# A change to a kernel

A Trainium2 kernel in raw Bass. Each change is traced through the code before it is run; then its result is given, and at the end why.

## The inputs

The reference program's inputs, by name, type and shape:

~~~text
x: float32 [16, 256, 512]
ctx_1024: float32 [16, 256, 512]
mask_Bx1x1xS2_if1: int32 [16, 1, 1, 256]
mask_BxS2_bk0: bool [16, 256]
L0_xattn_Wv: float32 [512, 512]
L0_xattn_bv: float32 [512]
L0_xattn_Wk: float32 [512, 512]
L0_xattn_bk: float32 [512]
L0_xattn_Wq: float32 [512, 512]
L0_xattn_bq: float32 [512]
L0_xattn_Wo: float32 [512, 512]
L0_xattn_bo: float32 [512]
L0_ffn_w_gate: float32 [2048, 512]
L0_ffn_w_up: float32 [2048, 512]
L0_ffn_w_down: float32 [512, 2048]
L1_xattn_ln_g: float32 [512]
L1_xattn_ln_b: float32 [512]
L1_xattn_Wq: float32 [512, 512]
L1_xattn_Wkv: float32 [512, 1024]
L1_xattn_Wo: float32 [512, 512]
L1_ffn_w_gate: float32 [8, 512]
L1_ffn_w1: float32 [8, 512, 256]
L1_ffn_w2: float32 [8, 256, 512]
L1_ffn_w3: float32 [8, 512, 256]
L1_ffn_sw1: float32 [512, 512]
L1_ffn_sw2: float32 [512, 512]
L1_ffn_sw3: float32 [512, 512]
L1_ffn_expert_bias: float32 [8]
~~~

## The kernel

This version passes the check below. Parts that the changes do not touch are left out, as marked.

~~~python
import concourse.bass as bass
from concourse import mybir
from contextlib import ExitStack
import math
F32 = mybir.dt.float32
F32R = mybir.dt.float32r
BF16 = mybir.dt.bfloat16
U32 = mybir.dt.uint32
ALU = mybir.AluOpType
ACT = mybir.ActivationFunctionType
AX = mybir.AxisListType
P = 128
BATCH, SEQ, DIM = 16, 256, 512
TOK = BATCH * SEQ
KC = DIM // P
QT = SEQ // P
EPS = 1e-5
BIG = 3.0e38
HI, LO = 0, 1
TERMS = ((HI, HI), (LO, HI), (HI, LO))
def wait_for(engine, semaphore, count):
    if not isinstance(count, int) or count > 0:
        engine.wait_ge(semaphore, count)
def wait_apart(engine, semaphore, count):
    if not isinstance(count, int) or count > 0:
        engine.wait_ge(semaphore, count)
        engine.nop(nofuse=True)
class Element:
# ... lines 29 to 33 left out
    def has(self, k):
        return not isinstance(self.n, int) or self.n + k < self.count
    def dma(self):
        return self.index * 16 + 16
def run_elements(engine, count, iteration, ahead=2, group=2, cut=None):
# ... lines 39 to 51 left out
def clear_semaphores(nc, sems):
    nums = sorted(s.num for s in sems)
    at = 0
    while at < len(nums):
        end = at + 1
        while end < len(nums) and nums[end] == nums[end - 1] + 1:
            end += 1
        nc.gpsimd.sem_clear(range(nums[at], nums[end - 1] + 1))
        at = end
def rows_of(t, el, tiles=QT):
    return t[bass.ts(el.n, tiles * P), :].rearrange("(t p) d -> p t d", p=P)
KB = 1024
# ... lines 64 to 68 left out
class UnitOrder:
# ... lines 70 to 79 left out
    def bank(self, u, el):
        if isinstance(el.n, int) and el.n == 0 and u not in self.behind:
            return self.prologue.index(u) % 2
        return self.iteration.index(u) % 2
    def count(self, kinds, u, el):
        def upto(n):
            return sum(v[0] in kinds for v, _ in self.order[:self.place[u, n] + 1])
        if isinstance(el.n, int):
# ... lines 88 to 90 left out
    def before_in_bank(self, u, el):
        n = el.n if isinstance(el.n, int) else self.MIDDLE
# ... lines 93 to 96 left out
def attention_phase(nc, ctx, banks, tag, heads, x_in, ctx_in, mask_in, mask_value, x_out, w_views, q_bias, k_bias,
# ... lines 98 to 102 left out
    QUADS = heads // 4
# ... lines 104 to 107 left out
    def sb(name, at, shape, dt=F32):
        return nc.alloc_sbuf_tensor_at(f"{tag}_{name}", shape, dt, offset=SB_BASE + at)
    smalls = [places["smalls"] * KB]
    def small(name, shape, dt=F32):
        at = smalls[0]
        smalls[0] += (math.prod(shape[1:]) * 4 + 31) // 32 * 32
        return sb(name, at, shape, dt)
# ... lines 115 to 123 left out
    qT = [placed(f"qT{i}", [P, 2, KC, SEQ], F32R) for i in range(2)]
    kT = [placed(f"kT{i}", [P, 2, KC, SEQ], F32R) for i in range(2)]
    xnT = placed("xnT", [P, 2, KC, SEQ], F32R)
    cT = placed("cT", [P, 2, KC, SEQ], F32R)
    cT_odd = [placed(f"cT_odd{part}", [P, KC, SEQ], F32R) for part in (HI, LO)] if prior else None
    xn = placed("xn", [P, QT, DIM])
    probs = placed("probs", [P, 4, 2, QT, SEQ])
    pT = placed("pT", [P, 2, hpg, QT, SEQ])
# ... lines 132 to 134 left out
    oT = [placed(f"oT{i}", [P, 2, KC, SEQ], F32R) for i in range(OT_SETS)]
    oT_last = None if prior else sb("oT_last", 52 * KB, [P, 2, KC, SEQ], F32R)
    mraw = placed("mraw", [P, 2, SEQ], mask_in.dtype)
    mbias = placed("mbias", [P, 2, SEQ])
    bo_row = None if out_bias is None else placed("bo_row", [P, DIM])
    ident = small("ident", [P, P])
    cols = small("cols", [P, 6, KC])
    BQ, BK, BV, GAIN, LBIAS = range(5)
# ... lines 143 to 162 left out
    s_bank, x_bank, pt_bank, o_bank = banks[0:4], banks[4:6], banks[6], banks[7]
    w_loaded = [sem(f"w_loaded{i}") for i in range(4)]
    (cols_loaded, ident_zero, consts_ready, w_gained, w_hi, w_lo, qbias_step, qbias_mm, cols_ready,
# ... lines 166 to 168 left out
     pt_done, even_out, odd_out, pv_done, othi_done, otlo_done, out_done) = [sem(s) for s in (
# ... lines 170 to 173 left out
         "pt_done even_out odd_out pv_done othi_done otlo_done out_done").split()]
# ... lines 175 to 186 left out
    BEHIND = ("o0", "o1")
    POOL_NORMS_EVEN = QUADS == 4
    ROWS_FIRST = "tx0" if QUADS == 2 else None
    def finished(parts):
        return [u.rstrip("b") for u in parts if u[-1] != "a"]
    UNITS = [u for quad in SLOTS for parts in quad for u in finished(parts)]
    ALL, SPLIT = "tvkqo", "tkq"
    PROLOGUE = ["tc0", "tc1", "tx0", "tx1", "k0", "k1", "q0", "v0", "v1", "q1"]
    if prior:
        PROLOGUE = ["tx0", "k0", "tx1", "q0", "v0", "k1", "q1", "v1"]
    units = UnitOrder(PROLOGUE, UNITS, BEHIND, batches)
    NCOLS = sum(b is not None for b in (q_bias, k_bias, v_bias, ln_gain, ln_bias, out_bias))
    def last_batch(el):
        return isinstance(el.n, int) and el.n == batches - 1
    def quads_left(el, q):
        return (el.n - batches) * QUADS + q if isinstance(el.n, int) and el.n >= batches - 2 else None
    def filled(el):
        return QUADS == 4 and last_batch(el)
    def turned_out(el):
        return oT_last if filled(el) else oT[el.par % OT_SETS]
    def bank_of(el, u):
        if u in BEHIND and last_batch(el):
            return {"o0": s_bank[0], "o1": s_bank[1] if QUADS == 4 else pt_bank}[u]
        if u == "o1" and filled(el.plus(1)):
            return x_bank[0]
# ... lines 212 to 218 stand in the diff
    def exists(el, u):
        n = el.n
        return not isinstance(n, int) or 0 <= n + units.offset(u) < batches
    def has_before(el):
        return not isinstance(el.n, int) or el.n > 0
    def rows_first(el):
        return has_before(el) and exists(el, ROWS_FIRST)
    def next_quad(el, q):
        return (el, q + 1) if q + 1 < QUADS else (el.plus(1), 0)
# ... lines 228 to 235 stand in the diff
        bias = {"q": BQ, "k": BK}[u[0]]
        if (q_bias is None and not normed_twice) if u[0] == "q" else k_bias is None:
            bias = None
        return [2 * int(u[1]), 2 * int(u[1]) + 1], bias
    def slot_of(q, h):
        return 2 * (q % 2) + h // 2
    last = Element(0, batches - 1, batches)
    context_from = "v1" if prior else "tc1"
    but_one = Element(0, batches - 2, batches)
    gone = {"x": (xn_ready, batches * QT), "context": (x_done, units.count(ALL, context_from, last)),
            "even context": (x_done, units.count(ALL, context_from, but_one)),
            "xn": (x_done, units.count(ALL, "tx1", last)), "wv": (x_done, units.count(ALL, "v1", last)),
            "wk": (x_done, units.count(ALL, "k1", last)), "wq": (x_done, units.count(ALL, "q1", last)),
            "even q, k": (s_done, (batches - 1) * QUADS * S_SETS), "odd q, k": (s_done, batches * QUADS * S_SETS),
            "scores": (ttr_done, batches * heads * QT), "probs": (pt_done, batches * heads),
            "pT": (pv_done, batches * QUADS), "o_bank": (otlo_done, batches * QUADS),
            "values": (v_done, batches * QT), "work banks": (out_done, (batches - 1) * QT),
            "second work bank": (out_done, (batches - 1) * QT - 1),
            "first scores bank": (out_done, batches * QT - 1), "all": (out_done, batches * QT)}
    made = {"rows": stored, "context": (kept_stored, batches * 32)}
    def turned_context(el, part):
        return cT_odd[part][:] if prior and el.par == 1 else cT[:, part]
    def load_weight(sp, name, half=None):
# ... lines 259 to 263 left out
    def load_columns(sp):
        for n, b in enumerate((q_bias, k_bias, v_bias, ln_gain, ln_bias)):
            if b is not None:
                sp.dma_start(cols[:, n, :], b.rearrange("(k p) -> p k", p=P),
# ... lines 268 to 273 left out
    def load_masks(sp):
        for par in range(2):
            sp.dma_start(mraw[:, par], mask_in[par:par + 1, :].broadcast_to([P, SEQ])).then_inc(m_loaded[par], 16)
    def load_kept(sp, el):
        if not isinstance(el.n, int) or el.n > 1:
# ... lines 279 to 295 left out
    def sync_beside(sp, tile):
        if tile == 29:
            sp.wait_ge(*prior.gone["x"])
            sp.wait_ge(prior.made["rows"][0], 16)
            sp.wait_ge(prior.made["rows"][1], 16)
            load_first(sp, xbuf[0][:], x_in, 0, x_loaded)
    def sync_behind(sp):
        sp.wait_ge(*prior.gone["hidden"])
        sp.wait_ge(prior.made["rows"][0], 32)
        sp.wait_ge(prior.made["rows"][1], 32)
# ... lines 306 to 308 left out
    def sync(sp, beside=None):
# ... lines 310 to 314 left out
        def load(el):
            xs, cs = rows_of(x_in, el), None if prior else rows_of(ctx_in, el)
            ms = mask_in[bass.ds(el.n, 1), :].broadcast_to([P, SEQ])
# ... lines 318 to 345 left out
        else:
            for par in range(2):
                sp.wait_ge(*prior.made["all rows"][par])
            load_kept(sp, Element(0, 1, batches))
        def iteration(el):
            if el.has(2):
                load(el.plus(2))
            if beside and last_batch(el.plus(1)):
                beside.sync_first(sp)
            nxt, prev = el.plus(1), el.plus(-1)
            if has_before(el):
                store(prev)
            if el.has(1):
                rs = rows_of(x_in, nxt)
                if has_before(el):
# ... lines 361 to 366 left out
            if beside and last_batch(el.plus(1)):
# ... lines 368 to 383 left out
    def normalise(pool, el):
# ... lines 385 to 390 left out
        if not isinstance(el.n, int) or el.n > 0:
# ... lines 392 to 407 left out
    def query_bias_rows(pool, step):
# ... lines 409 to 411 left out
        if step < 2:
            for k in (2 * step, 2 * step + 1):
                nc.gpsimd.tensor_scalar(bias_rows[:, k], stage_q[:, k * DIM:(k + 1) * DIM], cols[:, LBIAS, k:k + 1], 0.0,
# ... lines 415 to 417 left out
        to, add = ((0, 1), (2, 3), (0, 2))[step - 2]
# ... lines 419 to 476 left out
    def bias_column(act):
        act.wait_ge(qbias_mm, 1)
        nc.scalar.activation(cols[:, BQ], s_bank[0][:, 0:KC], ACT.Copy, scale=-2.0).then_inc(cols_ready, 1)
    def hi_of_weight(act, name):
# ... lines 481 to 484 left out
        nc.scalar.activation(w[:, HI].rearrange("p k n -> p (k n)"), stage, ACT.Copy).then_inc(w_hi, 1)
# ... lines 486 to 489 left out
    def hi_of(act, el, u):
# ... lines 491 to 495 left out
        if u[0] == "v":
            nc.scalar.activation(vb[:, el.par, t], src[:], ACT.Copy).then_inc(v_done, 1)
        elif u[0] == "t":
# ... lines 499 to 501 left out
            nc.scalar.activation(dst[:, HI, :, t * P:(t + 1) * P],
                                 src[:].rearrange("p (k n) -> p k n", k=KC), ACT.Copy) \
                .then_inc(hi_done, 1)
        else:
            dst = {"q": qT, "k": kT}[u[0]]
            fs, bias = feature_rows(u)
            if bias is None:
                nc.scalar.activation(dst[el.par][:, HI, fs[0]:fs[0] + 2].rearrange("p f n -> p (f n)"),
                                     src[:], ACT.Copy).then_inc(hi_done, 1)
            else:
                for m, f in enumerate(fs):
                    last = nc.scalar.activation(dst[el.par][:, HI, f], src[:, m * SEQ:(m + 1) * SEQ],
                                                ACT.Identity, bias=cols[:, bias, f:f + 1])
                last.then_inc(hi_done, 1)
    def gain_weight(act):
# ... lines 517 to 520 left out
        for k in range(KC):
            rows = stage[:, k * DIM:(k + 1) * DIM]
            nc.scalar.activation(rows, rows, ACT.Identity, scale=cols[:, GAIN, k:k + 1]).then_inc(w_gained, 1)
# ... lines 524 to 527 left out
            if tile == 13:
                bias_column(act)
            hi_of_weight(act, MADE[tile - 10])
    def scalar_units(act, part):
        for u in PROLOGUE[:1] if part == 0 else PROLOGUE[1:3]:
            hi_of(act, Element(0, 0, batches), u)
    def scalar(act, beside=None):
        def hi_of_slot(el, q, j):
            for u in finished(SLOTS[q][j]):
                if exists(el, u) and not (u == ROWS_FIRST and rows_first(el)):
                    hi_of(act, owner(el, u), u)
            if beside and QUADS == 2 and quads_left(el, q):
                beside.scalar_slot(act, quads_left(el, q), j)
        def exps(el, q, h):
            s = slot_of(q, h)
            for t in range(QT):
                act.wait_ge(ttr_done, (el.n * heads + 4 * q + h) * QT + t + 1)
                pr = probs[:, s, h % 2, t]
                nc.scalar.activation(pr, pr, ACT.Exp, bias=negm[:, s, h % 2, t:t + 1], scale=-1.0,
                                     accum_out=ssum[:, s, QT * (h % 2) + t:QT * (h % 2) + t + 1]) \
                    .then_inc(exp_done, 1)
        def probs_out(el, q, j):
            h = 4 * q + j
            act.wait_ge(pt_done, el.n * heads + h + 1)
# ... lines 552 to 566 stand in the diff
            hi_of(act, start, "v0")
            exps(start, 0, 0)
            exps(start, 0, 1)
            hi_of(act, start, "k1")
            exps(start, 0, 2)
            exps(start, 0, 3)
            hi_of(act, start, "q1")
            hi_of(act, start, "v1")
        else:
            hi_of(act, start, "tc0")
            hi_of(act, start, "tc1")
            hi_of_weight(act, "Wk")
            hi_of(act, start, "tx0")
            hi_of(act, start, "tx1")
            hi_of_weight(act, "Wq")
            hi_of(act, start, "k0")
            hi_of_weight(act, "Wv")
            hi_of(act, start, "k1")
            hi_of(act, start, "q0")
            hi_of_weight(act, "Wo")
            hi_of(act, start, "v0")
            exps(start, 0, 0)
            exps(start, 0, 1)
            hi_of(act, start, "v1")
# ... lines 591 to 593 left out
        def quad_of_16(el, q):
# ... lines 595 to 602 left out
            probs_out(el, q, 1)
# ... lines 604 to 611 left out
            probs_out(el, q, 3)
# ... lines 613 to 619 left out
        def quad_of_8(el, q):
# ... lines 621 to 630 left out
            probs_out(el, q, 1)
            if q == 0 and more:
                exps(ne, nq, 1)
            if last_batch(el):
# ... lines 635 to 637 left out
            if not last_batch(el):
# ... lines 639 to 642 left out
            probs_out(el, q, 3)
# ... lines 644 to 650 left out
        attn_hi(Element(0, batches - 1, batches), QUADS - 1)
    def lo_of_weight(dve, name, piece=None):
        n, _, stage, w = WEIGHTS[name]
        hi, lo = (w[:, part].rearrange("p k n -> p (k n)") for part in (HI, LO))
        cut = slice(0, KC * DIM) if piece is None else slice(piece * DIM, (piece + 1) * DIM)
        dve.wait_ge(w_hi, n + 1)
        last = nc.vector.tensor_tensor(lo[:, cut], stage[:, cut], hi[:, cut].bitcast(F32), ALU.subtract)
# ... lines 658 to 685 left out
    def lo_of(dve, el, u):
# ... lines 687 to 694 left out
        if u[0] == "t":
            dst = {"c": cT, "x": xnT}[u[1]]
            cut = slice(t * P, (t + 1) * P)
            nc.vector.tensor_tensor(dst[:, LO, :, cut], src[:].rearrange("p (k n) -> p k n", k=KC),
                                    dst[:, HI, :, cut].bitcast(F32), ALU.subtract).then_inc(lo_done, 1)
            return
        dst = {"q": qT, "k": kT}[u[0]]
        fs, bias = feature_rows(u)
        if bias is None:
            hi, lo = (dst[el.par][:, part, fs[0]:fs[0] + 2].rearrange("p f n -> p (f n)")
                      for part in (HI, LO))
            nc.vector.tensor_tensor(lo, src[:], hi.bitcast(F32), ALU.subtract).then_inc(lo_done, 1)
        else:
            for m, f in enumerate(fs):
                last = nc.vector.scalar_tensor_tensor(
                    dst[el.par][:, LO, f], src[:, m * SEQ:(m + 1) * SEQ], cols[:, bias, f:f + 1],
                    dst[el.par][:, HI, f].bitcast(F32), ALU.add, ALU.subtract)
# ... lines 712 to 722 left out
    def vector(dve, beside=None):
        def scores_out(el, q, h):
            s = slot_of(q, h)
            wait_apart(dve, s_done, (el.n * QUADS + q) * S_SETS + h * S_SETS // 4 + 1)
            for t in range(QT):
                nc.vector.tensor_tensor_reduce(
                    out=probs[:, s, h % 2, t], in0=s_bank[h][:, t * SEQ:(t + 1) * SEQ],
                    in1=mbias[:, el.par], scale=-sm_scale, scalar=BIG, op0=ALU.add, op1=ALU.min,
                    accum_out=negm[:, s, h % 2, t:t + 1]).then_inc(ttr_done, 1)
        def probs_out(el, q, j):
            h = 4 * q + j
            dve.wait_ge(pt_done, el.n * heads + h + 1)
            nc.vector.tensor_copy(pT[:, (h // hpg) % 2, h % hpg].rearrange("p t n -> p (t n)"), pt_bank[:]) \
                .then_inc(even_out, 1)
        def recip(el, q, m):
            s, pair = slot_of(q, 2 * m), el.n * pairs + 2 * q + m
            dve.wait_ge(exp_done, (pair + 1) * 2 * QT)
            nc.vector.reciprocal(rinv[:, s], ssum[:, s]).then_inc(recip_done, 1)
            if POOL_NORMS_EVEN:
                return
            dve.wait_ge(recip_done, pair + 1)
            for t in range(QT):
                pr = probs[:, s, 0, t]
                last = nc.vector.tensor_scalar(pr, pr, rinv[:, s, t:t + 1], None, ALU.mult)
            last.then_inc(even_normed, 1)
        def lo_of_slot(el, q, j):
            for u in finished(SLOTS[q][j]):
                if exists(el, u) and not (u == ROWS_FIRST and rows_first(el)):
                    lo_of(dve, owner(el, u), u)
# ... lines 752 to 768 stand in the diff
            for h in range(4):
                scores_out(start, 0, h)
            recip(start, 0, 0)
            lo_of(dve, start, "k1")
            row_stats(dve, Element(0, 1, batches))
            recip(start, 0, 1)
            lo_of(dve, start, "q1")
        else:
            row_stats(dve, start)
            lo_of(dve, start, "tc0")
            lo_of(dve, start, "tc1")
            lo_of_weight(dve, "Wk")
            lo_of(dve, start, "tx0")
            lo_of(dve, start, "tx1")
            lo_of_weight(dve, "Wq")
            lo_of(dve, start, "k0")
            lo_of(dve, start, "k1")
            lo_of_weight(dve, "Wv")
            lo_of(dve, start, "q0")
            mask_bias(dve, start)
            lo_of_weight(dve, "Wo")
            dve.wait_ge(mbias_ready, 1)
            for h in range(4):
                scores_out(start, 0, h)
            recip(start, 0, 0)
            row_stats(dve, Element(0, 1, batches))
            lo_of(dve, start, "q1")
        def lows_of_slot_behind(el, q, j):
            pe_el, pq = (el, q - 1) if q > 0 else (el.plus(-1), QUADS - 1)
            if q > 0 or has_before(el):
                for u in finished(SLOTS[pq][j]):
                    if exists(pe_el, u) and not (j == 2 and u[0] == "o") and not (u == "o1" and filled(el)):
                        lo_of(dve, owner(pe_el, u), u)
# ... lines 802 to 808 stand in the diff
            if q == 2 and filled(el):
                rows_out(dve, but_one, 1)
            lows_of_slot_behind(el, q, 2)
            if q == 1:
# ... lines 813 to 818 stand in the diff
                scores_out(ne, nq, 1)
            attn_lo_before(el, q)
            lo_of_slot(el, q, 0)
            if more:
                scores_out(ne, nq, 2)
            probs_out(el, q, 2)
            if more:
                recip(ne, nq, 0)
            lo_of_slot(el, q, 1)
            for u in finished(SLOTS[q][2]):
                if u[0] == "o" and exists(el, u):
                    lo_of(dve, owner(el, u), u)
            if more:
                scores_out(ne, nq, 3)
            if q == 1 and el.has(1):
                mask_bias(dve, el.plus(1))
            if q == 1 and el.has(2):
                row_stats(dve, el.plus(2))
        def quad_of_8(el, q):
            ne, nq = next_quad(el, q)
            more = nq > 0 or el.has(1)
            if q > 0:
                lo_of_slot(el, q - 1, 3)
            elif has_before(el):
# ... lines 843 to 849 left out
            probs_out(el, q, 0)
# ... lines 851 to 859 left out
            if last_batch(el):
# ... lines 861 to 863 left out
            probs_out(el, q, 2)
            if not last_batch(el):
# ... lines 866 to 879 left out
        last = Element(0, batches - 1, batches)
        attn_lo(last, QUADS - 1)
# ... lines 882 to 895 left out
    def bank_free(pe, el, u):
        if u in BEHIND and last_batch(el):
            if QUADS == 4:
                pe.wait_ge(ttr_done, (batches * heads - 3 + int(u[1])) * QT)
            elif u == "o0":
# ... lines 901 to 906 left out
        if u == "o1" and filled(el.plus(1)):
            v, ve = "k1", last
        if v is None:
            if prior:
                pe.wait_ge(*prior.gone["gate bank" if u == "tx0" else "up bank"])
# ... lines 912 to 923 left out
    def use(pe, el, u, ks=None):
# ... lines 925 to 938 left out
        elif u[0] in "vo":
# ... lines 940 to 942 left out
            for k in halves:
                if u[0] == "o" and t == 0:
                    pe.wait_ge(otlo_done, quads_upto(el, k // GPQ))
# ... lines 946 to 950 left out
        else:
# ... lines 952 to 956 left out
            for m, f in enumerate(feature_rows(u)[0]):
                if part == "ab"[1 - m]:
                    continue
                for k in range(KC):
                    for a, b in TERMS:
                        last = nc.tensor.matmul(dst[:, m * SEQ:(m + 1) * SEQ],
# ... lines 963 to 977 left out
    def tensor(pe, beside=None):
# ... lines 979 to 983 left out
        def scores(el, q):
            pe.wait_ge(lo_done, units.count(SPLIT, quad_needs(q), el))
            wait_for(pe, ttr_done, (el.n * QUADS + q) * 4 * QT)
            def products(t, hs):
                for a, b in TERMS:
                    for h in hs:
                        f = (4 * q + h) // hpg
                        r = slice((h % hpg) * hd, (h % hpg + 1) * hd)
                        last = nc.tensor.matmul(
                            s_bank[h][:, t * SEQ:(t + 1) * SEQ],
                            qT[el.par][r, a, f, t * P:(t + 1) * P], kT[el.par][r, b, f],
                            start=((a, b) == TERMS[0]), stop=((a, b) == TERMS[-1]))
                return last
            for n in range(S_SETS):
                for t in range(QT):
                    last = products(t, range(n * hpg, (n + 1) * hpg))
                last.then_inc(s_done, 1)
        def transpose_probs(el, q, j):
            p, m, s = 2 * q + j // 2, j % 2, slot_of(q, j)
            pe.wait_ge(odd_normed if m else even_normed, el.n * pairs + p + 1)
            wait_for(pe, even_out if m else odd_out, el.n * pairs + p + m)
            for kt in range(QT):
                for t in range(QT):
                    last = nc.tensor.transpose(pt_bank[:, kt * SEQ + t * P:kt * SEQ + (t + 1) * P],
                                               probs[:, s, m, t, kt * P:(kt + 1) * P], ident[:])
            last.then_inc(pt_done, 1)
        def probs_v(el, q):
# ... lines 1011 to 1030 stand in the diff
            pe.wait_ge(*prior.gone["all"])
            scores(Element(0, 0, batches), 0)
            for u in PROLOGUE[5:]:
                use(pe, Element(0, 0, batches), u)
        else:
            pe.wait_ge(consts_ready, 2)
            needs = {"k0": "Wk", "q0": "Wq", "v0": "Wv"}
            for u in PROLOGUE[:8]:
                if u in needs:
                    pe.wait_ge(w_lo, WEIGHTS[needs[u]][0] + 1)
                use(pe, Element(0, 0, batches), u)
            scores(Element(0, 0, batches), 0)
            for u in PROLOGUE[8:]:
                use(pe, Element(0, 0, batches), u)
            pe.wait_ge(w_lo, WEIGHTS["Wo"][0] + 1)
        def fill(el, q, j):
            for u, ks in LAST_FILL.get((q, j), ()):
                if u == "gate":
                    beside.first_gate(pe, ks)
                elif u == "up":
                    beside.first_up(pe, ks)
                elif u.startswith("before "):
                    use(pe, el.plus(-1), u[7:], ks)
                else:
                    use(pe, el, u, ks)
        def iteration(el):
            for q in range(QUADS):
                ne, nq = next_quad(el, q)
# ... lines 1059 to 1070 stand in the diff
                        if nq > 0 or el.has(1):
                            scores(ne, nq)
                        if beside and beside.totals_at(el, q):
                            beside.tensor_totals_read(pe)
                        probs_v_before(el, q)
                    if beside and QUADS == 2 and quads_left(el, q):
                        beside.tensor_ahead(pe, quads_left(el, q), j)
                    if filled(el):
                        fill(el, q, j)
                        continue
                    use_slot(el, q, j)
                    if beside and QUADS == 2 and quads_left(el, q):
                        beside.tensor_beside(pe, quads_left(el, q), j)
        run_elements(pe, batches, iteration, ahead=AHEAD, cut=CUT)
        last = Element(0, batches - 1, batches)
        probs_v(last, QUADS - 1)
        if QUADS == 4:
            for u in BEHIND:
                use(pe, last, u, (2,))
            if beside:
                beside.first_gate(pe, 3)
                beside.first_up(pe, 3)
            for u in BEHIND:
                use(pe, last, u, (3,))
# ... lines 1095 to 1108 left out
def ternary_ffn_phase(nc, ctx, banks, tag, x_in, x_out, w_gate, w_up, w_down, prior, tiles=TOK // P):
# ... lines 1110 to 1116 left out
    SCALES_AT = 5
    BLOCKS_AT = 6
    def sb(name, at, shape, dt=F32):
        return nc.alloc_sbuf_tensor_at(f"{tag}_{name}", shape, dt, offset=SB_BASE + at)
# ... lines 1121 to 1125 left out
    def small(name, shape, dt=F32):
        at = smalls[0]
        smalls[0] += (math.prod(shape[1:]) * (4 if dt == F32 else 2) + 31) // 32 * 32
        return sb(name, at, shape, dt)
# ... lines 1130 to 1133 left out
    at = iter((0, 4, 12, 28, 44, 52, 60))
    resb = sb("resb", next(at) * KB, [P, 2, DIM])
    gate = sb("gate", next(at) * KB, [P, 4, DIM])
    hid = sb("hid", next(at) * KB, [P, 2, inner])
    hround = sb("hround", next(at) * KB, [P, 2, inner])
    hq = sb("hq", next(at) * KB, [P, 2, inner], BF16)
    hqT = sb("hqT", next(at) * KB, [P, 2, IK, P], BF16)
    xqT = sb("xqT", next(at) * KB, [P, 2, KC, P], BF16)
# ... lines 1142 to 1167 left out
    gate_turned, up_turned, down_turned = [[sem(f"{w}_turned{half}") for half in range(2)] for w in ("gate", "up", "down")]
# ... lines 1169 to 1172 left out
    sum_bank = banks[7][:, SEQ:]
# ... lines 1174 to 1184 left out
    def rows(t, el):
# ... lines 1186 to 1191 left out
        return (xfirst if el.n in (0, 1) else xbuf)[:, el.par]
    def load_x(sp, el):
        src = rows(x_in, el)
        wait_apart(sp, xn_ready, el.n - 1)
        sp.dma_start(x_rows(el), src).then_inc(x_loaded[el.par], 16)
    def turn_weight(sp, n, i):
        rows_at = slice(i * inner // TURNS, (i + 1) * inner // TURNS)
        sp.dma_start_transpose((wg, wu)[n][:, :, rows_at], tern_rows[n][rows_at]) \
          .then_inc((gate_turned, up_turned)[n][i // (TURNS // 2)], 16)
    def turn_down(sp, i):
        k = IK // TURNS
        sp.dma_start_transpose(wd[:, k * i:k * i + k], tern_down[:, k * i * P:(k * i + k) * P]) \
          .then_inc(down_turned[i // (TURNS // 2)], 16)
    def turn_x(sp, el):
        wait_apart(sp, u_done, (el.n - 1) * NC)
        wait_apart(sp, xq_ready, el.n + 1)
        sp.dma_start_transpose(xqT[:, el.par], xq[:, el.par]).then_inc(tx_out[el.par], 16)
    SUMS = {(0, 1): 0, (0, 2): 1, (0, 3): 2, (5, 0): PIECES - 1}
    def summed_at(el, quad):
        if isinstance(el.n, int) and not 1 <= el.n <= 4:
            return SUMS.get((el.n, quad))
        if el.late or quad == 1:
            return None
        return 3 * el.n + (0, None, 1, 2)[quad]
    def block_at(el, quad):
        if el.late or (isinstance(el.n, int) and BLOCKS_AT <= el.n < BLOCKS_AT + PIECES // 2):
# ... lines 1218 to 1224 stand in the diff
            sp.dma_start(part[:, n], views[n][bass.ts(i, P), :]).then_inc(s_loaded, 16)
    def load_gate(sp, i):
        sp.dma_start(part[:, 0], views[0][bass.ts(i, P), :]).then_inc(gate_loaded, 16)
    def load_others(sp, i):
        for n in (1, 2):
            sp.dma_start(part[:, n], views[n][bass.ts(i, P), :]).then_inc(others_loaded, 16)
    def sync_sums(sp, el):
        for quad in range(4):
            i, b = summed_at(el, quad), block_at(el, quad)
            if i is not None:
                wait_apart(sp, w_abs, i + 1)
                if not isinstance(i, int) or i + 1 < PIECES:
                    load_sums(sp, i + 1)
                else:
                    load_others(sp, 0)
                    load_gate(sp, 0)
            if b is not None and quad % 2 == 0:
                wait_apart(sp, others_integer, b + 1)
                sp.dma_start(tern_rows[1:3, bass.ts(b, P)].rearrange("n p d -> p n d"), tern[:, 1:3]).then_inc(others_free, 16)
                if not isinstance(b, int) or b + 1 < PIECES:
                    load_others(sp, b + 1)
            elif b is not None:
                wait_apart(sp, gate_integer, b + 1)
                sp.dma_start(tern_rows[0, bass.ts(b, P)], tern[:, 0]).then_inc(gate_free, 16)
                if not isinstance(b, int) or b + 1 < PIECES:
                    load_gate(sp, b + 1)
    def sync_first(sp):
        sp.wait_ge(gate_free, (PIECES + 1) * 16)
        sp.wait_ge(others_free, (PIECES + 1) * 16)
        sp.wait_ge(prior.made["rows"][0], 16)
        for el in first[:2]:
# ... lines 1256 to 1258 left out
        for el in first[:2]:
# ... lines 1260 to 1266 left out
    def sync_behind(sp):
        sp.wait_ge(prior.made["rows"][1], 16)
# ... lines 1269 to 1273 left out
    gone = {"x": (xn_ready, tiles), "xn": (xq_ready, tiles), "hidden": (h_round, tiles * HALVES), "even hidden": (h_round, (tiles - 1) * HALVES),
            "gates": (h_done, tiles * NC),
            "gate bank": (silu_done, tiles * NC), "up bank": (h_done, tiles * NC), "all": (out_done, tiles)}
    made = {"rows": stored, "all rows": [(s, tiles // 2 * 16) for s in stored], "context": prior.made["context"]}
# ... lines 1278 to 1280 left out
    def half_of_tile(half):
        return slice(half * HK * P, (half + 1) * HK * P)
    def number(el):
        return el.n if isinstance(el.n, int) else None
    def sync(sp, beside=None):
        def load_res(el):
            src, prev = rows(x_in, el), el.plus(-2)
# ... lines 1288 to 1296 left out
        def iteration(el):
            if beside and number(el):
                beside.sync_beside(sp, el.n)
            if el.n == tiles - 8:
                for stores in prior.made["rows"]:
# ... lines 1302 to 1314 left out
            dst = rows(x_out, el)
# ... lines 1316 to 1363 left out
    def quantise_x(pool, el):
# ... lines 1365 to 1368 left out
        if not isinstance(el.n, int) or el.n > 1:
# ... lines 1370 to 1372 left out
    def gpsimd(pool, beside=None):
        def round_h(el):
            wait_apart(pool, hmax_step, el.n * 2 + 2)
            for half in range(HALVES):
                cut = half_of_tile(half)
                if not isinstance(el.n, int) or el.n > 1:
# ... lines 1379 to 1393 left out
    def scalar_chunk(act, el, quad):
# ... lines 1395 to 1397 left out
        if quad % 2 == 0:
            wait_apart(act, others_rounded, 2 * b + 2)
            wait_apart(act, others_free, 16 * b + 16)
            nc.scalar.activation(tern[:, 1:3].rearrange("p n d -> p (n d)"), part[:, 1:3].rearrange("p n d -> p (n d)"),
                                 ACT.Sign, bias=-MAGIC).then_inc(others_integer, 1)
        else:
            wait_apart(act, gate_rounded, b + 1)
            wait_apart(act, gate_free, 16 * b + 16)
            nc.scalar.activation(tern[:, 0], part[:, 0], ACT.Sign, bias=-MAGIC).then_inc(gate_integer, 1)
# ... lines 1407 to 1411 left out
    def silus(act, el, cs):
        for c in cs:
# ... lines 1414 to 1417 left out
            nc.scalar.activation(gate[:, c % 4], g_bank[c % 2][:], ACT.Silu, scale=xs[:, el.par, 0:1]) \
# ... lines 1419 to 1421 left out
    def scalar(act, beside=None):
        silus(act, first[0], [2, 3])
        silus(act, first[1], [0, 1])
        def integers_h(el, half):
            act.wait_ge(h_round, el.n * HALVES + half + 1)
            if not isinstance(el.n, int) or el.n > 1:
                act.wait_ge(th_out[half][el.par], el.plus(-2).dma())
            cut = half_of_tile(half)
            nc.scalar.activation(hq[:, el.par, cut], hround[:, el.par, cut], ACT.Copy, bias=-MAGIC).then_inc(hq_ready, 1)
# ... lines 1431 to 1450 left out
    def vector_scales(dve, el, quad):
        if isinstance(el.n, int) and (el.n, quad) == (SCALES_AT, 1):
# ... lines 1453 to 1482 left out
        elif quad in (-7, -6):
# ... lines 1484 to 1488 left out
    def hidden(dve, el, cs=range(NC), steady=True):
# ... lines 1490 to 1496 left out
        for c in cs:
            dve.wait_ge(u_done, el.n * NC + c + 1)
            dve.wait_ge(silu_done, el.n * NC + c + 1)
            nc.vector.scalar_tensor_tensor(hid[:, el.par, c * DIM:(c + 1) * DIM], u_bank[c % 2][:],
                                           xs[:, el.par, 1:2], gate[:, c % 4], ALU.mult, ALU.mult) \
# ... lines 1502 to 1605 left out
def routed_ffn_phase(nc, ctx, banks, tag, x_in, out, w_gate, w1, w2, w3, sw1, sw2, sw3, expert_bias, prior, spent, cleared,
                     tiles=TOK // P):
    EXPERTS, HID = w1.shape[0], w1.shape[2]
# ... lines 1609 to 1616 left out
    def sb(name, at, shape, dt=F32):
        return nc.alloc_sbuf_tensor_at(f"{tag}_{name}", shape, dt, offset=SB_BASE + at)
# ... lines 1619 to 1622 left out
    def row_of_smalls(start):
        at = [start]
        def small(name, shape, dt=F32):
            here = at[0]
            at[0] += (math.prod(shape[1:]) * 4 + 31) // 32 * 32
            return sb(name, here, shape, dt)
        return small
    sw = [sb(n, at * KB, [P, 2, KC, DIM], F32R) for n, at in (("s1", 64), ("s3", 132), ("s2", 116))]
    raw = [[sb(f"raw{n}_{half}", at * KB, [P, 2, DIM]) for half, at in enumerate(places)]
           for n, places in enumerate(((12, 188), (16, 195), (0, 60)))]
    raw_gate = sb("raw_gate", 96 * KB, [P, DIM])
    xnT = [sb(f"xnT{i}", at * KB, [P, 2, KC, WIDE], F32R) for i, at in enumerate((80, 44))]
    hidT = [sb(f"hidT{i}", at * KB, [P, 2, KC, WIDE], F32R) for i, at in enumerate((28, 180))]
    EH = EXPERTS // 2
    ew13 = [[sb(f"{n}_{h}", at * KB, [P, EH, KC, HID]) for h, at in enumerate((0, 164))] for n in ("ew1", "ew3")]
    ew2 = [sb(f"ew2_{h}", at * KB, [P, EH, HK, DIM]) for h, at in enumerate((0, 164))]
# ... lines 1639 to 1644 left out
    onehot = [sb(f"onehot{i}", at * KB, [P, 4, P], F32R) for i, at in enumerate((60, 62, 203, 205, 94))]
# ... lines 1646 to 1676 left out
    lower_e, before = [small(n, [P, EXPERTS, EXPERTS]) for n in ("lower_e", "before")]
# ... lines 1678 to 1702 left out
    last = Element(LAST // 2, LAST % 2, groups)
# ... lines 1704 to 1710 left out
    def number(g):
        return g.n if isinstance(g.n, int) else None
    def before_last(g):
        return number(g) == LAST - 1
    def has_before(g):
        return number(g) != 0
# ... lines 1717 to 1720 left out
    def last_order():
        units = [(u, f) for f in range(KC) for u in ("gate", "up", "down before")] + [("down", t) for t in range(TILES)]
# ... lines 1723 to 1747 left out
    def sync_beside(sp):
# ... lines 1749 to 1755 left out
        for par in range(2):
            sp.wait_ge(prior.made["rows"][par], 16)
# ... lines 1758 to 1763 left out
    def sync(sp):
# ... lines 1765 to 1769 left out
        def load_r(g, h):
            src = half_rows(x_in, g, h)
            if has_before(g):
# ... lines 1773 to 1784 left out
        def iteration(g):
            for h in range(2):
                if has_before(g):
# ... lines 1788 to 1840 left out
    def gpsimd(pool):
        def lo_h(g, f):
            wait_apart(pool, h_hi, g.n * KC + f + 1)
            nc.gpsimd.tensor_tensor(hidT[g.par][:, LO, f], hid[:, f % 2], hidT[g.par][:, HI, f].bitcast(F32),
                                    ALU.subtract).then_inc(h_lo, 1)
# ... lines 1846 to 1872 left out
        def iteration(g):
            if number(g) == LAST:
                pool.wait_ge(u_done, LAST * KC)
                nc.gpsimd.memset(hsumT[:], 0.0).then_inc(zeros_again, 1)
                for u, i, half in last_order():
                    if u == "slot" and is_step(i):
                        rows_hi(i)
                    elif u == "up" and half == 1:
# ... lines 1881 to 1889 left out
    def hi_x(act, g, t):
        act.wait_ge(tx_done, g.n * TILES + t + 1)
        nc.scalar.activation(xnT[g.par][:, HI, :, t * P:(t + 1) * P],
                             t_bank[t][:].rearrange("p (k n) -> p k n", k=KC), ACT.Copy).then_inc(tx_hi, 1)
    def scalar_slot(act, quad, j):
        for i in TURNED.get((quad, j), ()):
# ... lines 1896 to 1899 left out
            nc.scalar.activation(sw[n][:, HI, k], turn_bank(i)[:], ACT.Copy).then_inc(w_hi, 1)
# ... lines 1901 to 1904 left out
    def scalar(act):
# ... lines 1906 to 1909 left out
        def hi_h(g, f):
# ... lines 1911 to 1913 left out
            nc.scalar.activation(hidT[g.par][:, HI, f], hid[:, f % 2], ACT.Copy).then_inc(h_hi, 1)
        def logits_out(g):
            act.wait_ge(lT_done, g.n + 1)
            wait_for(act, lg_done, g.n)
            nc.scalar.activation(logitsT[:], l_bank[0:64, :], ACT.Copy).then_inc(lT_out, 1)
# ... lines 1919 to 1921 left out
        def turned_onehot(i):
            wait_for(act, ab_done, 4 * (i - 1))
            act.wait_ge(ohT_done, i + 1)
            nc.scalar.activation(onehotT[:, i % 2], ohT_bank[:], ACT.Copy).then_inc(ohT_out, 1)
# ... lines 1926 to 1932 left out
        def iteration(g):
            if number(g) == LAST:
                for u, i, half in last_order():
# ... lines 1936 to 1940 left out
                    elif u == "gate" and half == 1:
                        silu(g, i)
                    elif u == "up" and half == 1:
                        hi_h(g, i)
                    elif u == "end" and i == 0:
                        act.wait_ge(hsumT_done, 1)
                        act.wait_ge(zeros_again, 1)
                        for half in range(2):
                            nc.scalar.activation(
                                hsumT[:, :, 4 * half:4 * half + 4, 0:EXPERTS],
                                l_bank[:, 0:HK * P].rearrange("p (k c b n) -> p k c b n", k=HK, c=4, b=2)
                                [:, :, :, 0, half * EXPERTS:(half + 1) * EXPERTS], ACT.Copy).then_inc(hsumT_ready, 1)
                    elif u == "end" and i == 1:
                        act.wait_ge(fourths_done, 1)
                        nc.scalar.activation(fourths[:], ab_bank[0][:], ACT.Copy).then_inc(fourths_out, 1)
# ... lines 1956 to 1972 left out
            if number(g) == 0:
                act.wait_ge(table_done, 1)
                nc.scalar.activation(table[:], l_bank[:, 0:HID], ACT.Copy).then_inc(table_hi, 1)
# ... lines 1976 to 1986 left out
    def lo_x(dve, g, t):
        dve.wait_ge(tx_hi, g.n * TILES + t + 1)
        part = xnT[g.par][:, :, :, t * P:(t + 1) * P]
        nc.vector.tensor_tensor(part[:, LO], t_bank[t][:].rearrange("p (k n) -> p k n", k=KC), part[:, HI].bitcast(F32),
                        ALU.subtract).then_inc(tx_lo, 1)
    def vector_slot(dve, quad, j):
        for i in TURNED.get((quad, j), ()):
            n, k = turns[i]
            dve.wait_ge(w_hi, i + 1)
            nc.vector.tensor_tensor(sw[n][:, LO, k], turn_bank(i)[:], sw[n][:, HI, k].bitcast(F32), ALU.subtract) \
                .then_inc(w_lo, 1)
        if (quad, j) == (-1, 1):
# ... lines 1999 to 2003 left out
            nc.vector.tensor_tensor(gateT[:, :, LO, 0:EXPERTS], gate_in, gateT[:, :, HI, 0:EXPERTS].bitcast(F32),
                                    ALU.subtract).then_inc(gate_split, 1)
# ... lines 2006 to 2014 left out
    def vector_behind(dve):
# ... lines 2016 to 2018 left out
        for at in (EXPERTS, 3 * EXPERTS):
            ins = nc.vector.tensor_copy(xT_first[:, :, at:at + EXPERTS],
# ... lines 2021 to 2023 left out
    def vector(dve):
# ... lines 2025 to 2060 left out
        def route_scores(g):
# ... lines 2062 to 2067 left out
            V.tensor_tensor(expo[:], lg[:], over_experts(top[:]), ALU.subtract).then_inc(shifted, 1)
# ... lines 2069 to 2101 left out
        def runs():
# ... lines 2103 to 2106 left out
            step(None, V.tensor_tensor(before[:], l_bank[:, 0:EXPERTS].unsqueeze(1).broadcast_to([P, EXPERTS, EXPERTS]),
                                       lower_e[:], ALU.mult))
            step(None, V.reduce_sum(run_start[:], before[:], AX.X))
# ... lines 2110 to 2120 left out
        def rows_lo(i):
            for j in range(4):
                dve.wait_ge(hrow_hi, 4 * i + j + 1)
                V.scalar_tensor_tensor(hrow[:, i % 2, j, HID:2 * HID], act_a[:, i % 2, j],
                                       weight[:, 2 * i + j // 2, j % 2:j % 2 + 1], hrow[:, i % 2, j, 0:HID].bitcast(F32),
                                       ALU.mult, ALU.subtract).then_inc(hrow_lo, 1)
# ... lines 2127 to 2137 left out
        def iteration(g):
            if number(g) == LAST:
                for u, i, half in last_order():
# ... lines 2141 to 2145 left out
                    elif u == "up" and half == 1:
                        hidden(g, i)
                    elif u == "down before" and half == 1:
# ... lines 2149 to 2160 left out
            for f in range(KC):
# ... lines 2162 to 2174 left out
                if has_before(g):
# ... lines 2176 to 2210 left out
        if (quad, j) in ((-2, 3), (-1, 0)):
# ... lines 2212 to 2238 left out
        if (quad, j) in ROWS_TURNED:
# ... lines 2240 to 2245 left out
    def tensor(pe):
# ... lines 2247 to 2262 left out
        def gate(g, f, ks):
# ... lines 2264 to 2268 left out
        def up(g, f, ks):
# ... lines 2270 to 2293 left out
        def expert_rows(n):
# ... lines 2295 to 2299 left out
            for h in range(2):
                window = slice(EXPERTS - h * EXPERTS, 5 * EXPERTS - h * EXPERTS)
# ... lines 2302 to 2347 left out
        pe.wait_ge(*prior.gone["o_bank"])
        logits_turned(first[0])
        def iteration(g):
            every = range(KC)
            if number(g) == LAST:
                for u, i, half in last_order():
                    ks = every[2 * half:2 * half + 2]
                    if u == "gate":
                        gate(g, i, ks)
                    elif u == "up":
                        up(g, i, ks)
                    elif u == "down before":
# ... lines 2360 to 2372 left out
            for f in range(KC):
                gate(g, f, every)
# ... lines 2375 to 2382 left out
                up(g, f, every)
                if f == 1:
                    logits(g.plus(1))
                if has_before(g):
# ... lines 2387 to 2403 left out
def decoder_kernel(nc, x, ctx_1024, mask_if, mask_bk, a_wv, a_bv, a_wk, a_bk, a_wq, a_bq, a_wo, a_bo, f_gate, f_up, f_down,
                   c_gain, c_bias, c_wq, c_wkv, c_wo, m_gate, m_w1, m_w2, m_w3, m_sw1, m_sw2, m_sw3, m_bias, out):
    def rows(t):
# ... lines 2407 to 2409 left out
    x_rows, ctx_rows, out_rows = rows(x), rows(ctx_1024), rows(out)
    kept = nc.dram_tensor("kept", (2 * BATCH, P, KC, SEQ), F32, kind="Internal").ap()
# ... lines 2412 to 2418 left out
    with ExitStack() as ctx:
        banks = [ctx.enter_context(nc.psum_tensor(f"bank{i}", [P, 512], F32)) for i in range(8)]
# ... lines 2421 to 2466 left out
def kernel(**inputs):
# ... lines 2468 to 2476 left out
    args.append(nc.dram_tensor("out_0_dram", (BATCH, SEQ, DIM), F32, kind="ExternalOutput").ap())
    decoder_kernel(nc, *args)
    return run_bass_kernel_spmd(nc, [arrays], core_ids=[0]).results[0]["out_0_dram"]
~~~

## The check

Each version is built for the chip and then run in the instruction-level simulator with its race detector on. The run must end, and the outputs must be finite and agree with the reference within bounds. A version can fail by a data race, a semaphore race, a deadlock, NaN or inf, wrong values, a read of memory that it has not written, or a refusal by the build. The simulator fills memory that was never written with NaN and refuses most reads of bytes that still belong to an earlier tile.

## Change 1, to the kernel above

~~~diff
--- before.py
+++ after.py
@@ -212,7 +212,7 @@
         return x_bank[units.bank(u, el)]
     LAST_FILL = {(0, 1): [("before o0", (0, 1))], (0, 2): [("before o0", (2, 3))], (0, 3): [("before o1", (0,))],
                  (1, 1): [("before o1", (1,))], (1, 2): [("before o1", (2,))], (1, 3): [("before o1", (3,)), ("gate", 0)],
-                 (2, 1): [("o0", (0,)), ("o1", (0,))], (2, 2): [("up", 0)], (2, 3): [("gate", 1)],
+                 (2, 1): [("up", 0)], (2, 2): [("o0", (0,)), ("o1", (0,))], (2, 3): [("gate", 1)],
                  (3, 0): [("o0", (1,)), ("o1", (1,))], (3, 1): [("up", 1)], (3, 2): [("gate", 2)], (3, 3): [("up", 2)]}
     def owner(el, u):
         return el.plus(units.offset(u))
@@ -228,8 +228,23 @@
     def quad_needs(q):
         return "q" + str(q // 2 if QUADS == 4 else q)
     GPQ = GROUPS // QUADS
+    def scores_lead(q):
+        return QUADS == 2 or q % 2 == 0
     def quad_before(el, q):
         return (el, q - 1) if q > 0 else (el.plus(-1), QUADS - 1)
+    def quads_behind(el, q):
+        if QUADS == 2 or last_batch(el) and q == QUADS - 1:
+            return [quad_before(el, q)] if q > 0 or has_before(el) else []
+        if q % 2 or q == 0 and not has_before(el):
+            return []
+        pe, pq = quad_before(el, q)
+        return [(pe, pq - 1), (pe, pq)]
+    def burst_of(el, q):
+        apart = QUADS == 2 or last_batch(el) and q >= QUADS - 2
+        return (q, q) if apart else (q // 2 * 2, q // 2 * 2 + 1)
+    def attn_columns(q):
+        at = q % 2 * SEQ if QUADS == 4 else 0
+        return slice(at, at + GPQ * SEQ)
     def quads_upto(el, q):
         return el.n * QUADS + q + 1
     def feature_rows(u):
@@ -552,15 +567,15 @@
             nc.scalar.activation(pT[:, (h // hpg) % 2, h % hpg].rearrange("p t n -> p (t n)"),
                                  pt_bank[:], ACT.Copy).then_inc(odd_out, 1)
         def attn_hi(el, q):
-            act.wait_ge(pv_done, quads_upto(el, q))
+            act.wait_ge(pv_done, quads_upto(el, burst_of(el, q)[1]))
             rows = turned_out(el)[:, HI, q * GPQ:(q + 1) * GPQ].rearrange("p g n -> p (g n)")
             if v_bias is None:
-                nc.scalar.activation(rows, o_bank[:, 0:GPQ * SEQ], ACT.Copy).then_inc(othi_done, 1)
+                nc.scalar.activation(rows, o_bank[:, attn_columns(q)], ACT.Copy).then_inc(othi_done, 1)
             else:
-                nc.scalar.activation(rows, o_bank[:, 0:SEQ], ACT.Identity, bias=cols[:, BV, q:q + 1]).then_inc(othi_done, 1)
+                nc.scalar.activation(rows, o_bank[:, attn_columns(q)], ACT.Identity, bias=cols[:, BV, q:q + 1]).then_inc(othi_done, 1)
         def attn_hi_before(el, q):
-            if q > 0 or has_before(el):
-                attn_hi(*quad_before(el, q))
+            for before in quads_behind(el, q):
+                attn_hi(*before)
         start = Element(0, 0, batches)
         if prior:
             hi_of(act, start, "q0")
@@ -752,17 +767,17 @@
             if beside and QUADS == 2 and quads_left(el, q):
                 beside.vector_slot(dve, quads_left(el, q), j)
         def attn_lo(el, q):
-            dve.wait_ge(othi_done, quads_upto(el, q))
+            dve.wait_ge(othi_done, quads_upto(el, burst_of(el, q)[1]))
             hi, lo = (turned_out(el)[:, part, q * GPQ:(q + 1) * GPQ].rearrange("p g n -> p (g n)")
                       for part in (HI, LO))
             if v_bias is None:
-                nc.vector.tensor_tensor(lo, o_bank[:, 0:GPQ * SEQ], hi.bitcast(F32), ALU.subtract).then_inc(otlo_done, 1)
+                nc.vector.tensor_tensor(lo, o_bank[:, attn_columns(q)], hi.bitcast(F32), ALU.subtract).then_inc(otlo_done, 1)
             else:
-                nc.vector.scalar_tensor_tensor(lo, o_bank[:, 0:SEQ], cols[:, BV, q:q + 1], hi.bitcast(F32),
+                nc.vector.scalar_tensor_tensor(lo, o_bank[:, attn_columns(q)], cols[:, BV, q:q + 1], hi.bitcast(F32),
                                                ALU.add, ALU.subtract).then_inc(otlo_done, 1)
         def attn_lo_before(el, q):
-            if q > 0 or has_before(el):
-                attn_lo(*quad_before(el, q))
+            for before in quads_behind(el, q):
+                attn_lo(*before)
         start = Element(0, 0, batches)
         if prior:
             lo_of(dve, start, "q0")
@@ -802,7 +817,8 @@
         def quad_of_16(el, q):
             ne, nq = next_quad(el, q)
             more = nq > 0 or el.has(1)
-            probs_out(el, q, 0)
+            if not scores_lead(q):
+                probs_out(el, q, 0)
             if beside:
                 beside.vector_scales(dve, el, q)
             recip(el, q, 1)
@@ -813,6 +829,8 @@
                 lows_of_slot_behind(el, q, 3)
             if more:
                 scores_out(ne, nq, 0)
+            if scores_lead(q):
+                probs_out(el, q, 0)
             if q != 1:
                 lows_of_slot_behind(el, q, 3)
             if more:
@@ -1011,20 +1029,21 @@
             pe.wait_ge(even_out, el.n * pairs + 2 * (q + 1))
             pe.wait_ge(odd_out, el.n * pairs + 2 * (q + 1))
             pe.wait_ge(v_done, (el.n + 1) * QT)
-            wait_for(pe, otlo_done, quads_upto(el, q) - 1)
+            if burst_of(el, q)[0] == q:
+                wait_for(pe, otlo_done, quads_upto(el, q) - 1)
             for i in range(GPQ):
                 g = q * GPQ + i
                 for kt in range(QT):
                     for m in range(hpg):
                         c = slice(m * hd, (m + 1) * hd)
-                        last = nc.tensor.matmul(o_bank[c, i * SEQ:(i + 1) * SEQ],
+                        last = nc.tensor.matmul(o_bank[c, attn_columns(q).start + i * SEQ:attn_columns(q).start + (i + 1) * SEQ],
                                                 vb[:, el.par, kt, g * P + m * hd:g * P + (m + 1) * hd],
                                                 pT[:, g % 2, m, kt], start=(kt == 0), stop=(kt == QT - 1),
                                                 skip_group_check=True)
             last.then_inc(pv_done, 1)
         def probs_v_before(el, q):
-            if q > 0 or has_before(el):
-                probs_v(*quad_before(el, q))
+            for before in quads_behind(el, q):
+                probs_v(*before)
         if prior:
             use(pe, Element(0, 0, batches), "q0")
             use(pe, Element(0, 0, batches), "v0")
@@ -1059,12 +1078,12 @@
                 for j in range(4):
                     if j == 0 and q == 0 and QUADS == 2 and rows_first(el):
                         use(pe, owner(el, ROWS_FIRST), ROWS_FIRST)
-                    if j == 0 and QUADS == 2:
+                    if j == 0 and scores_lead(q):
                         if nq > 0 or el.has(1):
                             scores(ne, nq)
                         probs_v_before(el, q)
                     transpose_probs(el, q, j)
-                    if j == 0 and QUADS == 4:
+                    if j == 0 and not scores_lead(q):
                         if beside and beside.totals_at(el, q):
                             wait_for(pe, otlo_done, el.n * QUADS + q - 1)
                             beside.tensor_totals(pe)
@@ -1218,7 +1237,7 @@
             return 2 * el.n - 2 * BLOCKS_AT + quad // 2
         return None
     def totals_at(el, quad):
-        return isinstance(el.n, int) and (el.n, quad) == (SCALES_AT, 2)
+        return isinstance(el.n, int) and (el.n, quad) == (SCALES_AT, 3)
     views = (w_gate, w_up, w_down.rearrange("r (h c) -> (r h) c", c=DIM))
     def load_sums(sp, i):
         for n in range(3):
~~~

### Trace

1. Hunks in order.
- `LAST_FILL`: `("up", 0)` moves to slot (2,1), `o0`/`o1` at k = 0 to (2,2).
- New helpers `scores_lead`, `quads_behind`, `burst_of`, `attn_columns`.
- `attn_hi`: `pv_done` count now from `burst_of`, `o_bank` columns from `attn_columns`, loop over `quads_behind`.
- `attn_lo`: the same for `othi_done`; increments `otlo_done`.
- Vector `quad_of_16`: `probs_out(el, q, 0)` moves behind `scores_out(ne, nq, 0)` for even q (`pt_done`, `even_out`, `pT`, `pt_bank`, `probs`).
- `probs_v`: `otlo_done` wait only on a burst's first quad; output columns move.
- Tensor `iteration`: for even q, `scores` and `probs_v_before` precede `transpose_probs(el, q, 0)`.
- `totals_at`: quad 2 becomes quad 3 (`sum_bank = banks[7][:, SEQ:]`).

2. QUADS = 2 (8 heads). `scores_lead` is always true, `quads_behind` returns `quad_before`, `burst_of` gives (q, q), `attn_columns` gives 0:512. Every hunk reduces to the old text for this phase.

3. QUADS = 4 numbers. heads = 16, hd = 32. `f = (4 * q + h) // hpg` indexes KC = 4 rows, so hpg = 4; one group per quad, GPQ = 1; pairs = 8. `pT` is [P, 2, 4, 2, 256]. `attn_columns`: q even 0:256, q odd 256:512, inside the 512-column bank. No new buffer, so no space sum. Operands stay PSUM reads on ScalarE and VectorE, with one PSUM tensor input each.

4. `quads_behind` by hand. Batch 0: q = 0 [], q = 1 [], q = 2 [(0,0),(0,1)], q = 3 []. Batch 1, q = 0: [(0,2),(0,3)]. Batch 15: q = 0 [(14,2),(14,3)], q = 2 [(15,0),(15,1)], q = 3 [(15,2)], and the tail `probs_v(last, QUADS - 1)` covers (15,3). Each quad appears once and in order, so `pv_done`, `othi_done` and `otlo_done` still reach `quads_upto`, total 64.

5. Is `pT` overwritten before the deferred `probs_v` reads it? Writer: `pT[:, (h // hpg) % 2, h % hpg]`, with h = 4q + j, so slot q % 2. Reader: `pT[:, g % 2, m, kt]`, g = q. Quad 0 fills slot 0, quad 1 slot 1, quad 2 slot 0 again. `probs_out(el, 2, 0)` waits `pt_done >= 16n + 9`, raised by `transpose_probs(el, 2, 0)`, which the tensor loop now issues after `probs_v` of quads 0 and 1. A transpose is a matmul, and the Trainium skill, page "PSUM — Partial Sum Buffer", states that matmuls start and complete in program order. So both reads end before the copy. Slot 1 is rewritten in quad 3, later still. Batch 15, q = 3: `probs_v(15,2)` reads slot 0 while copies go to slot 1. Closed by the `pt_done` wait.

6. Two quads in one bank. `probs_v(0,0)` runs kt = 0 (`start`) and kt = 1 for heads m = 0..3, each on its own 32-partition quadrant, columns 0:256. `probs_v(0,1)` then starts on columns 256:512. Its `start` clears written-bits of the bank and quadrant, not data, and quad 0's group has already finished. Quad 0's sums survive.

7. Bank collisions in `o_bank`. The same PSUM page warns that two engines on one bank and quadrant collide even at disjoint columns. Batch 0, q = 2: `pv_done` goes 1, 2. `attn_hi(0,0)` and `attn_hi(0,1)` both wait `pv_done >= 2`, so ScalarE reads after both writes. `attn_lo` of both waits `othi_done >= 2`, so VectorE reads after both ScalarE reads. Next burst `probs_v(0,2)` waits `otlo_done >= 3 - 1 = 2`; `probs_v(0,3)` has no wait but sits behind it on TensorE. Batch 15: (15,2) waits `otlo_done >= 62`, (15,3) waits 63, `attn_hi` waits 63 and 64. The three engines take turns throughout.

8. Can TensorE and VectorE wait on each other at even q? TensorE order: `scores(ne, nq)`, `probs_v` twice, `transpose_probs(q, 0)`. `scores` for quad q+1 waits `ttr_done >= (4n + q + 1) * 8`, raised by `scores_out(ne, nq, 3)` in quad q−1, and `lo_done` for `quad_needs(q+1)`, "q0" at q = 0 and "q1" at q = 2. The same unit served the scores of quad q, issued a quad earlier, so it is met. The odd quads, where a new unit is needed, keep the old order. VectorE: `recip(el, q, 1)`, `scores_out(ne, nq, 0)` (needs `s_done`, which precedes the transpose), then `probs_out(q, 0)`. `probs_v` needs `even_out` and `odd_out` from quads q−2 and q−1 and `otlo_done` from quad q−2. No cycle on these lines. The ScalarE `quad_of_16` is left out.

9. `probs` slots. At even q, `scores_out(ne, nq, 0)` writes `probs[:, slot_of(q+1, 0), 0]`, slot 2, last read by `transpose_probs(q−1, 0)`. Its `s_done` wait comes from scores issued after that transpose. `transpose_probs(q, 0)` reads slot 0. `scores_out(ne, nq, 2)` writes slot 3, half 0, read by transpose (q−1, 2), also before those scores. At odd q the order is unchanged. `pt_bank` reuse is held by `wait_for(pe, even_out if m else odd_out, ...)`, counts untouched.

10. `sum_bank` shares columns 256:512 with odd quads. At (5, 3) `scores_lead` is false, so the block still runs. The printed wait is `otlo_done >= 20 + 3 - 1 = 22`. `quads_upto(5, 1) = 22`, raised by `attn_lo(5,1)` in VectorE quad 2, so the burst is fully read before `tensor_totals` writes, and the count needs nothing later on TensorE. `tensor_totals_read` precedes the next writer, `probs_v(5,2)` at (6, 0). The bodies of `tensor_totals`, `tensor_totals_read` and most of `vector_scales` are left out; a VectorE consumer at (5, 3) would sit behind `probs_out(5,3,0)`, and the totals' printed wait needs only `otlo_done` 22, already raised in quad 2.

11. Last-batch fill. `o0` at k = 0 waits `otlo_done >= quads_upto(15, 0) = 61` and, in `bank_free`, `ttr_done >= (256 - 3) * 2 = 506`, for `o1` 508. `attn_lo(15,0)` runs in VectorE quad 2 after `scores_out(15, 3, 1)` (count 508) and before `lo_of_slot`; it needs `othi_done >= 62`, which needs `pv_done >= 62` from j = 0. At slot (2,2) these come from work issued earlier on TensorE. k = 1 at (3,0) needs 62, k = 2 needs 63, k = 3 needs 64, all produced as in step 7. `first_up` is left out; at (2,1) it still follows `("gate", 0)` at (1,3).

12. Later reads of `vb` and writes of `oT`. `probs_v(n, 2)` now reads `vb[:, el.par]` at (n+1, 0), where (n, 3) was already read; quads 0 and 1 are read at (n, 2), earlier than that. `oT` rows 0 and 2 are written one quad later, row 1 and 3 as before, so overwrite guards only gain slack. The reader `use` waits `otlo_done` per k. `SLOTS` is left out; `o0` in quad 0 after j = 0 needs 4n + 4, produced by `attn_lo_before` ahead of `lo_of_slot(el, 0, 0)`, as row 3 already required.

13. Weighing. No printed line gives a race, a cycle or a wrong count. The riskiest new access is the unguarded `probs_v` of an odd quad into `o_bank[:, 256:512]`, closed by `wait_for(pe, otlo_done, quads_upto(el, q) - 1)` on the burst's first quad and by the burst-end `pv_done` wait in `attn_hi`. The remaining risk lies in the totals lines and the ScalarE order that are left out. The version should pass.

Verdict before the run: it passes the check (chance of passing: 66 in 100).

### Result

The version passed the check.

## Why change 1 passed

A near version failed with a data race:

~~~text
PsumBankConflict: PSUM bank conflict (core 0): DVE READ(bank7) and the earlier Activation READ(bank7) both use PSUM bank 7, partitions 0-31, and nothing orders them: the earlier instruction is Activation instruction #57 and engine DVE is only synchronized with Activation instructions through #56.
Prior Instruction I-5086 : ACT Activation wait:S[a_pv_done]>=2 out=[dt.float32r@a_oT0_68_set+256:[[2048, 128], [1, 256]]] in=[dt.float32@bank7_set+256:[[512, 128], [1, 256]], dt.float32@a_cols_74_set+9:[[24, 128], [1, 1]], 1, 0] func=ActivationFunctionType.Identity  update:S[a_othi_done]++1
[cut]
~~~

From that version to this one:

~~~diff
--- before.py
+++ after.py
@@ -768,5 +768,5 @@
                 beside.vector_slot(dve, quads_left(el, q), j)
         def attn_lo(el, q):
-            dve.wait_ge(othi_done, quads_upto(el, q))
+            dve.wait_ge(othi_done, quads_upto(el, burst_of(el, q)[1]))
             hi, lo = (turned_out(el)[:, part, q * GPQ:(q + 1) * GPQ].rearrange("p g n -> p (g n)")
                       for part in (HI, LO))
~~~

The change puts two quads into one PSUM bank: `attn_columns` gives even quads columns 0:256 of `o_bank` (`banks[7]`) and odd quads 256:512. The deciding rule is in the Trainium skill, page "PSUM — Partial Sum Buffer": two engines on one bank and quadrant at once collide, reads against reads and disjoint columns included. The message applies the same rule.

The line that keeps it is `dve.wait_ge(othi_done, quads_upto(el, burst_of(el, q)[1]))` in `attn_lo`. In batch 0 both `attn_lo(el, 0)` and `attn_lo(el, 1)` wait for `othi_done >= 2`, so VectorE reads only after both ScalarE reads.

The near version waited for `quads_upto(el, q)`, which is 1 for quad 0. That orders VectorE behind ScalarE's read of quad 0 only. The message names the unordered instruction: I-5086 waits for `a_pv_done>=2` and reads `bank7_set+256`, which is `attn_hi` of quad 1, Activation #57, while VectorE is synchronized through #56. The VectorE reader is likely `attn_lo` of quad 0; that part is cut.

The near version's wait also stands in the passing kernel. There each quad used columns 0:256 alone, and `wait_for(pe, otlo_done, quads_upto(el, q) - 1)` held every `probs_v`, so ScalarE's next read followed VectorE's. A run on the chip: not run.

The trace in hindsight. Step 7 decided it: "`attn_lo` of both waits `othi_done >= 2`" is the line that the near version lacked. Step 13 ranked the odd quad's `probs_v` as riskiest instead.

Step 12 holds outside the last batch, where `probs_v(15, 2)` stays at (15, 3), as steps 4 and 5 say. Its "overwrite guards only gain slack" covers `oT`; `vb` for quads 0 and 2 is read one quad later than before, but never later than the read for quad 3, which was already at (n+1, 0).

Steps 8, 10, 11 and 12 rested on left-out lines: ScalarE `quad_of_16`, the totals bodies, `first_up`, `SLOTS`. The pass settles these doubts for the simulator only.

To carry over. When a change lets two results share one PSUM bank at different columns, check that each engine's wait counts to the other engine's last access of the whole bank, not of its own columns; read against read counts.
